# A change to a kernel

A Trainium2 kernel in raw Bass. Each change is traced through the code before it is run; then its result is given, and at the end why.

## The inputs

From the reference program:

~~~python
kernel_name = 'mk_adaln_ffn_d1_seqx_r4_936328'
_drawn_inputs = setup_inputs
def setup_inputs(seed: int=0):
    np.random.seed(seed)
    _w = jnp.asarray
    def _rec_inputs():
        import jax
        import jax.numpy as jnp
        _rk = jax.random.key(seed)
        x = -1.394e-06 + 0.9999 * jax.random.normal(jax.random.fold_in(_rk, 1), (16, 256, 512), jnp.float32)
        _lenS = 256 - jax.random.randint(jax.random.fold_in(_rk, 7), (16,), 0, max(1, 256 // 4) + 1, jnp.int32)
        _lenS2 = 256 - jax.random.randint(jax.random.fold_in(_rk, 8), (16,), 0, max(1, 256 // 4) + 1, jnp.int32)
        cond_2048 = -0.00499425 + 1.0058 * jax.random.normal(jax.random.fold_in(_rk, 11), (16, 512), jnp.float32)
        return (x, cond_2048)
    x, cond_2048 = _rec_inputs()
    def _L0_cond_setup():
        import jax, jax.numpy as jnp
        import numpy as np
        B, T, D = (16, 128, 512)
        key = jax.random.key(seed)
        k0, k1, k2, k3 = jax.random.split(key, 4)
        scale = 1.0 / np.sqrt(D)
        return {'initial_state': jax.random.normal(k0, (B, D), jnp.float32), 'inputs': jax.random.normal(k1, (B, T, D), jnp.float32), 'W_ih': jax.random.normal(k2, (D, 3 * D), jnp.float32) * scale, 'W_hh': jax.random.normal(k3, (D, 3 * D), jnp.float32) * scale, 'b_ih': jnp.zeros((3 * D,), jnp.float32), 'b_hh': jnp.zeros((3 * D,), jnp.float32)}
    _L0_cond_all = _L0_cond_setup()
    _L0_cond_in = {k: v for k, v in _L0_cond_all.items() if k in ('W_ih', 'W_hh', 'b_ih', 'b_hh')}
    del _L0_cond_all
    def _L0_ffn_setup():
        import jax, jax.numpy as jnp
        import numpy as np
        TOP_K = 2
        key = jax.random.key(seed)
        ks = jax.random.split(key, 5)
        B, T, D, E, H = (4, 512, 512, 8, 352)
        s = 1.0 / np.sqrt(D)
        sh = 1.0 / np.sqrt(H)
        return {'x': jax.random.normal(ks[0], (B, T, D), dtype=jnp.float32), 'Wg': jax.random.normal(ks[1], (E, D), dtype=jnp.float32) * s, 'W1': jax.random.normal(ks[2], (E, H, D), dtype=jnp.float32) * s, 'W2': jax.random.normal(ks[3], (E, H, D), dtype=jnp.float32) * s, 'W3': jax.random.normal(ks[4], (E, D, H), dtype=jnp.float32) * sh}
    _L0_ffn_all = _L0_ffn_setup()
    _L0_ffn_in = {k: v for k, v in _L0_ffn_all.items() if k in ('Wg', 'W1', 'W2', 'W3')}
    del _L0_ffn_all
    return {'x': x, 'cond_2048': cond_2048, 'L0_cond_W_ih': _L0_cond_in['W_ih'], 'L0_cond_W_hh': _L0_cond_in['W_hh'], 'L0_cond_b_ih': _L0_cond_in['b_ih'], 'L0_cond_b_hh': _L0_cond_in['b_hh'], 'L0_ffn_Wg': _L0_ffn_in['Wg'], 'L0_ffn_W1': _L0_ffn_in['W1'], 'L0_ffn_W2': _L0_ffn_in['W2'], 'L0_ffn_W3': _L0_ffn_in['W3']}
def setup_inputs(seed=0):
    import zlib
    import numpy as np
    out = dict(_drawn_inputs(seed))
    spreads = {'L0_cond_b_ih': (0.0, 0.1), 'L0_cond_b_hh': (0.0, 0.323)}
    factors = {'cond_2048': 3.616}
    for name, (base, spread) in spreads.items():
        noise = np.random.default_rng([zlib.crc32(name.encode()), seed]).standard_normal(out[name].shape)
        drawn = base * np.exp(spread * noise) if base else spread * noise
        out[name] = jnp.asarray(drawn.astype(out[name].dtype))
    for name, factor in factors.items():
        out[name] = (out[name] * factor).astype(out[name].dtype)
    return out
~~~

## The kernel

This version passes the check below. Parts that the changes do not touch are left out, as marked.

~~~python
from contextlib import ExitStack
import concourse.bass as bass
from concourse import mybir
F32 = mybir.dt.float32
F32R = mybir.dt.float32r
F16 = mybir.dt.float16
I32 = mybir.dt.int32
U32 = mybir.dt.uint32
ALU = mybir.AluOpType
ACT = mybir.ActivationFunctionType
AX_X = mybir.AxisListType.X
RMAX = bass.bass_isa.ReduceOp.max
P = 128
def gru_moe_kernel(nc, x_feat, x_tok, h0_feat, w_hh, b_feat, w_gate, w_units, w_inproj, out):
    CHUNKS, _, K, CHUNK_TOK = x_feat.shape
    B = h0_feat.shape[2]
    D = K * P
    M = 3 * K
    E = w_gate.shape[2]
    UNITS = w_units.shape[0]
    HE = UNITS * P // E
    WI = w_inproj.shape[0]
    MW = M // WI
    NTOK = CHUNKS * CHUNK_TOK
    T = NTOK // B
    BS = 4
    BTOK = BS * B
    UNITS_X = NTOK // P
    GS = P // B
    GROUPS = NTOK // P
    CAP = NTOK
    SLOTS = CAP // P
    DUMMY = E * SLOTS
    TILES = (2 * NTOK + E * (P - 1)) // P
    FULL = -((E * (P - 1) - 2 * NTOK) // P)
    NOBODY = 1 << 20
# ... lines 37 to 51 stand in the diff
        return (j + 7) // 2 if j < FULL else GROUPS
    BLOCKS = T // BS
    BATCH = M // 2
    def batch_at(t):
# ... lines 56 to 66 stand in the diff
        if (t + 1 - FIRST) % CYCLE == 0 and t + 1 >= FIRST:
            work += [("X", (t + 1 - FIRST) // CYCLE)]
        return work
    main = [b for t in range(T) for b in blocks(t)]
    LAST = GROUPS - 1
    tail = [("R1", LAST)]
    for j in range(MAIN_TILES, TILES + 2):
# ... lines 74 to 80 stand in the diff
            tail += [("B", j)]
        if j == MAIN_TILES:
            tail += [("R2", LAST)]
        if j - 1 < TILES:
            tail += [("T", j - 1)]
    TR_NO = {b: n for n, b in enumerate([b for b in main + tail if b[0] in ("T", "R1")
                                              or b[0] == "X" and b[1] <= MAIN_TILES])}
# ... lines 88 to 90 left out
    for b in main + tail:
# ... lines 92 to 117 left out
    with ExitStack() as ctx:
        def sb(name, shape, dt=F32):
            return ctx.enter_context(nc.sbuf_tensor(name, shape, dt))
        def ps(name, shape, dt=F32):
            return ctx.enter_context(nc.psum_tensor(name, shape, dt))
        def sem(name):
            return ctx.enter_context(nc.semaphore(name))
        ident = sb("ident", [P, P], F16)
        earlier = sb("earlier", [P, P], F16)
        ones = sb("ones", [P, P], F16)
# ... lines 128 to 137 left out
        mags = sb("mags", [P, 12])
# ... lines 139 to 156 left out
        xgt = sb("xgt", [P, 4 * D], F16)
# ... lines 158 to 163 left out
        WORK = 4 * D
        work = sb("work", [P, WORK // 4 + 2 * HE + HB * P])
# ... lines 166 to 190 left out
        top = sb("top", [P, 8])
# ... lines 192 to 200 left out
        pos_i = sb("pos_i", [P, 2], I32)
# ... lines 202 to 210 left out
        fold = sb("fold", [P, E])
        taken = sb("taken", [P, 1])
        next_v = sb("next_v", [P, E])
# ... lines 214 to 220 stand in the diff
        tsc = sb("tsc", [P, 4, 4])
        wi_sum = sb("wi_sum", [P, WI])
        wi_max_sb = sb("wi_max_sb", [P, WI])
        wi_pw = sb("wi_pw", [P, WI])
# ... lines 225 to 230 stand in the diff
        h_tok = nc.dram_tensor("h_tok", [NTOK, 2 * D], F16, kind="Internal").ap()
        meta = nc.dram_tensor("meta", [(DUMMY + 1) * P, 2], F32, kind="Internal").ap()
        gr_ps = ps("gr_ps", [P, K, 2, B])
# ... lines 234 to 238 left out
        gi_ps = ps("gi_ps", [P, 512])
        y_ps = ps("y_ps", [P, 512])
        tr_ps = ps("tr_ps", [P, 1024], F16)
        BATCH_BANKS = (gi_ps, b_ps)
        def route_ps(g):
            return a_ps if g < LAST else gi_ps
        small_loaded = sem("small_loaded")
# ... lines 246 to 252 stand in the diff
        consts = sem("consts")
        setup = sem("setup")
        whh_mag = sem("whh_mag")
        mags_summed = sem("mags_summed")
        max_ready = sem("max_ready")
        wi_mag = sem("wi_mag")
        wi_max = sem("wi_max")
        wi_scaled = sem("wi_scaled")
        wi_hi = sem("wi_hi")
# ... lines 262 to 272 stand in the diff
        gi_mm = sem("gi_mm")
        gi_taken = sem("gi_taken")
        gates_open = sem("gates_open")
# ... lines 276 to 313 left out
        def h_parts(t):
            g, s = divmod(t, GS)
            return hlog[:, g % 2, :, :, s * B:(s + 1) * B]
        def raw_in(e, w):
            if e == E - 1:
                return (place(7, RAW3, RAW3 + RAW2), place(7, 0, RAW2), work[:, 0:HB * D])[w]
            return place(RAW_SLOT[e], *((0, RAW2), (RAW2, RAW3), (RAW3, SLOT))[w])
        def split_out(e, w, i):
            at, size = ((UP1, UP2 // 2), (UP2, UP2 // 2), (UP3, HB * D))[w]
            return wexp[:, e, at + i * size:at + (i + 1) * size]
        def weights(e, w, i):
            at, size = ((UP1, UP2 // 2), (UP2, UP2 // 2), (UP3, HB * D))[w]
            return wexp[:, bass.ds(e, 1), at + i * size:at + (i + 1) * size]
# ... lines 327 to 333 stand in the diff
        def _(sp):
            def load_x(u):
                if u:
                    sp.wait_ge(x_lo, u)
# ... lines 338 to 344 stand in the diff
                    while r < (e + 1) * HE:
                        u, r0 = divmod(r, P)
                        n = min(P - r0, (e + 1) * HE - r)
                        sp.dma_start(up[:, :, r - e * HE:r - e * HE + n],
                                     w_units[u][:, w * K * P:(w + 1) * K * P].rearrange("p (c h) -> p c h", h=P)
                                     [:, :, r0:r0 + n]).then_inc(got, 16)
                        r += n
                    return
                rows = w_units.rearrange("u p n -> (u p) n")[:, 2 * K * P:3 * K * P]
                for b in range(HB):
# ... lines 355 to 365 stand in the diff
                return sp.value_load(tile_list[j:j + 1, g:g + 1], min_val=0, max_val=DUMMY)
            def load_meta(j, v):
                sp.wait_ge(meta_stored, 32 * (min(stage(j), LAST) + 1))
                if j >= RING:
                    sp.wait_ge(y_added, 16 * (j - RING + 1))
                sp.dma_start(mt[:, j % RING], meta[bass.ds(v * P, P), :]).then_inc(mt_loaded[j % RING], 16)
            def load_scales(j, v):
                if j >= 4:
                    sp.wait_ge(ffn_ops, ffn(j - 4, "DOWN_SCALE"))
                elif j == 0:
                    sp.wait_ge(prep_scale, E)
                sp.dma_start(tsc[:, j % 4], etab[:, bass.ds((v >> 5) & 7, 1), :].rearrange("p o n -> p (o n)")
# ... lines 378 to 382 left out
            def store_rows(g):
                sp.wait_ge(tr_taken, TR_NO["R1", g] + 1)
                sp.dma_start(h_tok[g * P:(g + 1) * P], xrow[:]).then_inc(h_stored, 16)
            load_x(0)
            sp.dma_start(h_now[:, 1], h0_feat).then_inc(small_loaded, 16)
            sp.dma_start(bias[:], b_feat).then_inc(small_loaded, 16)
            sp.dma_start(wg_raw[:], w_gate).then_inc(small_loaded, 16)
            for k in range(K):
                sp.dma_start(whh_raw[:, k], w_hh[:, k]).then_inc(whh_loaded[k], 16)
            for p in range(WI):
                sp.dma_start(wi_raw(p), w_inproj[p]).then_inc(wi_loaded[p], 16)
            sp.wait_ge(wi_loaded[WI - 1], 16)
# ... lines 395 to 420 stand in the diff
            G = nc.gpsimd
            n_list = [0]
            def chain(ins):
                n_list[0] += 1
                ins.then_inc(list_ops, 1)
                pool.wait_ge(list_ops, n_list[0])
            def gather(j):
                pool.wait_ge(mt_loaded[j % RING], 16 * (j // RING + 1))
                there = min(stage(j), LAST) + 1
                pool.wait_ge(h_stored, 16 * there)
                if j - 2 > MAIN_TILES:
                    pool.wait_ge(x_mm, j - 2 - MAIN_TILES)
                elif j == MAIN_TILES + 1:
                    pool.wait_ge(gi_mm, 2 * BLOCKS)
                elif j:
                    last = j - 1 if j <= MAIN_TILES else j - 2
                    pool.wait_ge(tr_mm, TR_NO["X", last] + 1)
                else:
                    pool.wait_ge(prep_mag, 3 * E)
# ... lines 440 to 443 left out
            def add_rows(j):
                pool.wait_ge(y_taken, j + 1)
                if j:
                    pool.wait_ge(y_added, 16 * j)
                else:
                    pool.wait_ge(out_ready, 16 * len(OUT_AT))
                pool.indirect_dma_start(
                    out=out, out_offset=bass.IndirectOffsetOnAxis(ap=mt[:, j % RING, 0:1].bitcast(I32), axis=0),
                    in_=ysc[y_slot(j)], in_offset=None, compute_op=ALU.add,
                    bounds_check=NTOK - 1, oob_is_err=False).then_inc(y_added, 16)
# ... lines 454 to 463 left out
            def grow(g):
# ... lines 465 to 471 left out
                else:
                    chain(G.tensor_scalar(grown, fill[:], 0.0, None, ALU.is_gt))
                for i in range(3):
                    n = 1 << i
                    chain(G.tensor_tensor(scan[:, i + 1, E:2 * E], scan[:, i, E:2 * E],
                                          scan[:, i, E - n:2 * E - n], ALU.add))
                chain(G.tensor_tensor(ahead[:], row_no[:], tiles[:], ALU.subtract))
                chain(G.tensor_scalar(mine[:], scan[:, 3, E:2 * E], ahead[:, 0:1], None, ALU.is_equal))
                chain(G.tensor_tensor(mine[:], mine[:], grown, ALU.mult))
                chain(G.tensor_tensor(fold[:], mine[:], next_v[:], ALU.mult))
                for n in (4, 2, 1):
                    chain(G.tensor_tensor(fold[:, 0:n], fold[:, 0:n], fold[:, n:2 * n], ALU.add))
                chain(G.tensor_tensor(taken[:], taken[:], fold[:, 0:1], ALU.add))
                chain(G.tensor_tensor(tiles[:], tiles[:], scan[:, 3, 2 * E - 1:2 * E], ALU.add))
# ... lines 486 to 496 stand in the diff
            chain(G.affine_select(out=square[:, 0], in_=square[:, 0], compare_op=ALU.not_equal, fill=1.0,
# ... lines 498 to 506 stand in the diff
            pool.sem_inc(filled, 1)
            for raw in [raw_in(e, 2) for e in (0, 1, 2, 7)]:
                chain(G.memset(raw[HE - (HB - 1) * P:P, (HB - 1) * D:HB * D], 0.0))
            chain(G.memset(scan[:], 0.0))
            chain(G.memset(fill[:], 0.0))
            chain(G.memset(tiles[:], 0.0))
            chain(G.memset(taken[:], float(DUMMY)))
# ... lines 514 to 531 stand in the diff
                if t % GS == 4 and t >= GS:
                    append(t // GS - 1)
                    grow(t // GS - 1)
                for j in range(TILES):
                    if t == base(j) + 7:
# ... lines 537 to 546 stand in the diff
                if j >= MAIN_TILES + 2:
                    add_rows(j - 2)
            add_rows(TILES - 2)
            add_rows(TILES - 1)
            pool.wait_ge(y_added, 16 * TILES)
        @block.scalar
        def _(act):
# ... lines 554 to 561 stand in the diff
                             accum_out=x_sum[:]).then_inc(x_mag, 1)
            def x_high(u):
                act.wait_ge(x_scaled, u + 1)
                if u:
                    act.wait_ge(gi_mm, 4 * u)
                S.activation(xs[:, 0], x_raw[:], ACT.Copy, scale=x_sc[:]).then_inc(x_hi, 1)
            def wi_magnitude(p):
                act.wait_ge(wi_loaded[p], 16)
                if p:
                    act.wait_ge(wi_mag, p)
                else:
                    act.wait_ge(whh_mag, K)
                S.activation(prep_junk, wi_raw(p), ACT.Abs, accum_out=wi_sum[:, p:p + 1]).then_inc(wi_mag, 1)
            def wi_high(p):
                act.wait_ge(wi_scaled, p + 1)
# ... lines 577 to 585 stand in the diff
                            if e == 0:
                                act.wait_ge(setup, N_SETUP)
                            if e == 2:
                                act.wait_ge(wi_lo, WI)
                            if e == 4:
                                act.wait_ge(meta_filled, 16)
                            act.wait_ge(prep_lo, 3 * e)
                        if e == E - 1:
                            act.wait_ge(prep_lo, 3 * e + i)
                        S.activation(split_out(e, w, 0), raw_in(e, w), ACT.Copy, scale=prep_sc[:, w:w + 1]
                                     ).then_inc(prep_hi, 1)
            def seed(gh, values, seeded):
                S.activation(gh[:], values.unsqueeze(2).to_broadcast([P, K, 2, B]), ACT.Copy,
                             scale=scale(SC_SEED)).then_inc(seeded, 1)
            def gi_of(t, gate):
                i, at = t // BS, t % BS * B
                if t % BS == 0:
                    act.wait_ge(gi_taken, WI * i + 2 + gate)
                return gi[:, i % 2, gate * K:(gate + 1) * K, at:at + B]
            def gru_acts(t):
                act.wait_ge(gru_ops, gru(t, "R"))
                S.activation(rs[:], rpre[:], ACT.Sigmoid, scale=scale(SC_INV)).then_inc(sig_r, 1)
# ... lines 608 to 613 left out
                S.activation(nt[:], npre[:], ACT.Tanh).then_inc(tanh_n, 1)
                act.wait_ge(gru_ops, gru(t, "Z"))
                S.activation(zs[:], zpre[:], ACT.Sigmoid, scale=scale(SC_MINUS)).then_inc(sig_z, 1)
                if t + 1 < T and (t + 1) % BS:
                    seed(gz_ps, gi_of(t + 1, 1), z_seeded)
            def gate_sigmoid(j):
# ... lines 620 to 623 left out
                S.activation(sig[:], a_ps[:, 0:HE], ACT.Sigmoid, scale=inverse(j, 0)).then_inc(sig_a, 1)
# ... lines 625 to 628 left out
            def hidden_hi(j):
# ... lines 630 to 632 left out
                S.activation(hid16[:, 0, 0:HE], hid[:], ACT.Copy, scale=hscale[:, 0:1]).then_inc(hid_hi, 1)
            def take_turned(j):
# ... lines 635 to 637 left out
                S.copy(hidT[:].rearrange("p c t -> p (c t)"), tr_ps[:, 0:2 * HB * P]).then_inc(tr_taken, 1)
            def take_x(j):
                if j:
                    act.wait_ge(b_mm, j if j <= MAIN_TILES else j - 1)
                dst = xT[x_slot(j)].rearrange("p c t -> p (c t)")
                if j <= MAIN_TILES:
                    act.wait_ge(tr_mm, TR_NO["X", j] + 1)
                    S.copy(dst, tr_ps[:]).then_inc(tr_taken, 1)
                else:
                    act.wait_ge(x_mm, j - MAIN_TILES)
                    S.copy(dst, gn_bank[:].bitcast(F16)).then_inc(x_taken, 1)
            def take_rows(g):
# ... lines 650 to 652 left out
                act.wait_ge(x_mag, min(g + 3, UNITS_X))
                S.copy(xrow[:], tr_ps[:]).then_inc(tr_taken, 1)
            def take_y(j):
                act.wait_ge(d_mm, j + 1)
                if j:
                    act.wait_ge(y_added, 16 * (j if j < MAIN_TILES else j - 1))
                S.activation(ysc[y_slot(j)], y_ps[:], ACT.Copy, scale=yscale[:, j % 2:j % 2 + 1]
                             ).then_inc(y_taken, 1)
            def probabilities(g):
                act.wait_ge(route_ops, route(g, "GAP"))
                for i in range(2):
                    S.activation(meta_sb[:, g, i, 1:2], gap[:], ACT.Sigmoid,
                                 scale=sc[:, SC_GAP + i:SC_GAP + i + 1]).then_inc(probs, 1)
            x_magnitude(0)
            for k in range(K):
# ... lines 668 to 670 left out
                S.activation(prep_junk, whh_raw[:, k], ACT.Abs, accum_out=mags[:, k:k + 1]).then_inc(whh_mag, 1)
            x_high(0)
            wi_magnitude(0)
            for p in range(1, WI):
# ... lines 675 to 680 stand in the diff
            seed(gn_ps, bhn[:], n_seeded)
            seed(gz_ps, gi_of(0, 1), z_seeded)
            for t in range(T):
                gru_acts(t)
                j, s = divmod(t - FIRST, CYCLE)
                if j >= 0:
# ... lines 687 to 690 left out
                    elif s == 1:
                        magnitude(j)
                    elif s == 2:
# ... lines 694 to 696 left out
                if t >= GS and t % GS == 2:
                    take_rows(t // GS - 1)
                if t >= GS and t % GS == 3:
# ... lines 700 to 707 stand in the diff
                if t + 1 < T and (t + 1) % BS == 0:
                    seed(gz_ps, gi_of(t + 1, 1), z_seeded)
            take_rows(LAST)
            for j in range(MAIN_TILES, TILES):
# ... lines 712 to 714 left out
                if j > MAIN_TILES:
                    take_y(j - 2)
                else:
                    probabilities(LAST)
# ... lines 719 to 725 left out
        def _(dve):
            V = nc.vector
            n_setup = [0]
            def chain(ins):
# ... lines 730 to 740 stand in the diff
                V.scalar_tensor_tensor(out=xs[:, 1], in0=x_raw[:], scalar=x_sc[:], in1=xs[:, 0],
                                       op0=ALU.mult, op1=ALU.subtract).then_inc(x_lo, 1)
            def wi_scale(p):
                dve.wait_ge(wi_max, p + 1)
                powers(wi_pw[:, p:p + 1], wi_sc[:, p:p + 1], wi_max_sb[:, p:p + 1])
                chain(V.tensor_scalar(gi_inv[:, 0, p:p + 1], wi_pw[:, p:p + 1], 2.0 ** -28, x_pw[:],
                                      ALU.mult, ALU.mult))
                dve.sem_inc(wi_scaled, 1)
            def wi_low(p):
                dve.wait_ge(wi_hi, p + 1)
                V.scalar_tensor_tensor(out=wih[:, p, 1], in0=wi_raw(p), scalar=wi_sc[:, p:p + 1], in1=wih[:, p, 0],
                                       op0=ALU.mult, op1=ALU.subtract).then_inc(wi_lo, 1)
            def take_batch(n):
                i, q = divmod(n, 2)
                dve.wait_ge(gi_mm, n + 1)
                for a in range(2):
                    p = 2 * q + a
                    m = MW * p
                    V.scalar_tensor_tensor(
                        out=gi[:, i % 2, m:m + MW],
                        in0=BATCH_BANKS[q][:, a * MW * BTOK:(a + 1) * MW * BTOK].rearrange("p (m t) -> p m t", t=BTOK),
                        scalar=gi_inv[:, i // 2 % 2, p:p + 1],
                        in1=gi_bias[:, m:m + MW].unsqueeze(2).to_broadcast([P, MW, BTOK]),
                        op0=ALU.mult, op1=ALU.add).then_inc(gi_taken, 1)
            def powers(pw, s, mag):
                chain(V.tensor_scalar(mag, mag, 2.0 ** -40, None, ALU.max))
                chain(V.tensor_scalar(pw.bitcast(I32), mag.bitcast(I32), 0x7F800000, None, ALU.bitwise_and))
                chain(V.tensor_scalar(s.bitcast(I32), pw.bitcast(I32), -1.0, float((127 + 14 + 127) << 23),
# ... lines 769 to 790 stand in the diff
                                               in1=split_out(e, w, 0), op0=ALU.mult, op1=ALU.subtract
                                               ).then_inc(prep_lo, 1)
            def gru_step(t):
                now, new = t % 2, (t + 1) % 2
                i, at = t // BS, t % BS * B
                gi_n = gi[:, i % 2, 2 * K:M, at:at + B]
# ... lines 797 to 801 left out
                def halves(dst, gh):
                    op(V.tensor_reduce(dst, gh[:].rearrange("p k a b -> p k b a"), AX_X, ALU.add))
                if t % BS == 0:
                    dve.wait_ge(gi_taken, WI * (i + 1))
# ... lines 806 to 903 left out
            chain(V.tensor_reduce(mags[:, 5:6], h_now[:, 1].rearrange("p k b -> p (k b)"), AX_X, ALU.max,
                                  apply_absolute_value=True))
            chain(V.tensor_reduce(mags[:, 6:7], wg_raw[:].rearrange("p k e -> p (k e)"), AX_X, ALU.max,
                                  apply_absolute_value=True))
# ... lines 908 to 912 left out
            dve.sem_inc(mags_summed, 1)
            dve.wait_ge(max_ready, 1)
# ... lines 915 to 929 left out
            for k in range(K):
                chain(V.tensor_scalar(whh[:, 0, k], whh_raw[:, k], scale(SC_W), None, ALU.mult))
            for k in range(K):
                chain(V.scalar_tensor_tensor(out=whh[:, 1, k], in0=whh_raw[:, k], scalar=scale(SC_W),
                                             in1=whh[:, 0, k], op0=ALU.mult, op1=ALU.subtract))
                wi_scale(k)
                if k:
                    wi_low(k - 1)
            assert n_setup[0] == N_SETUP, n_setup
# ... lines 939 to 944 stand in the diff
                    take_batch(work[1])
                j, s = divmod(t - FIRST, CYCLE)
                if j >= 0:
                    if s == 0:
                        gate(j)
                    elif s == 1:
                        hidden(j)
                    elif s == 2:
# ... lines 953 to 955 left out
                if t >= GS:
                    g, s = divmod(t - GS, GS)
                    if s == 2:
                        choose(g)
                    elif s == 3:
                        take_ranks(g)
                    elif s == 4:
# ... lines 963 to 972 stand in the diff
                hidden(j)
                if j == MAIN_TILES:
                    take_ranks(LAST)
                    positions(LAST)
# ... lines 977 to 979 left out
        def _(pe):
            def recur(t):
                h = h_parts(t - 1 if t else 2 * GS - 1)
# ... lines 983 to 1005 left out
            def project(n):
                i, q = divmod(n, 2)
                pe.wait_ge(x_lo, i // 2 + 1)
                if n >= 2:
# ... lines 1010 to 1015 stand in the diff
                    if n < 2 and b == 0:
                        pe.wait_ge(wi_lo, p + 1)
                    for c, (x_part, w_part) in enumerate(PARTS):
                        for k in range(K):
                            mm = pe.matmul(BATCH_BANKS[q][:, m * BTOK:(m + 1) * BTOK],
                                           wih[:, p, w_part, (b * K + k) * P:(b * K + k + 1) * P],
                                           xs[:, x_part, k, at:at + BTOK],
# ... lines 1023 to 1025 left out
            def expert_of(j):
                g = stage(j)
                pe.wait_ge(list_ready, g + 1)
                v = pe.value_load(tile_list[j:j + 1, g:g + 1], min_val=0, max_val=DUMMY)
                experts[j] = (v >> 5) & 7
            def up(j, w):
                if w == 0:
                    if j <= MAIN_TILES:
                        pe.wait_ge(tr_taken, TR_NO["X", j] + 1)
                    else:
                        pe.wait_ge(x_taken, j - MAIN_TILES)
                    if j:
                        pe.wait_ge(ffn_ops, ffn(j - 1, "GATE"))
                    else:
                        pe.wait_ge(prep_lo, 3 * E)
                    if ROUTED_BEFORE_A[j]:
                        pe.wait_ge(route_ops, route(ROUTED_BEFORE_A[j] - 1, "COUNT"))
                else:
                    if j:
                        pe.wait_ge(ffn_ops, ffn(j - 1, "HID"))
                    pe.wait_ge(gi_taken, 2 * (BATCH_BEFORE_B[j] + 1))
                dst = (a_ps, b_ps)[w][:, 0:HE]
                for i, (a, b) in enumerate(PARTS):
                    part = weights(experts[j], w, b).rearrange("p o (k h) -> p (o k) h", k=K)
                    for k in range(K):
                        mm = pe.matmul(dst, xT[x_slot(j)][:, a * K + k], part[:, k],
# ... lines 1052 to 1058 stand in the diff
                    dst = gn_bank[:].bitcast(F16)
                    if j - 1 > MAIN_TILES:
                        pe.wait_ge(x_taken, j - 1 - MAIN_TILES)
                elif TR_NO["X", j]:
                    pe.wait_ge(tr_taken, TR_NO["X", j])
                for c in range(2 * K):
                    mm = pe.transpose(dst[:, c * P:(c + 1) * P], xg[x_slot(j)][:, c * P:(c + 1) * P], ident[:])
                mm.then_inc(tr_mm if j <= MAIN_TILES else x_mm, 1)
            def turn_hidden(j):
# ... lines 1068 to 1070 left out
                for i in range(2):
                    for b in range(HB):
                        at = (i * HB + b) * P
# ... lines 1074 to 1087 left out
            def turn_rows(g):
# ... lines 1089 to 1094 left out
                if g == LAST:
                    pe.wait_ge(gru_ops, gru(T - 1, "H_LO"))
                    pe.wait_ge(gi_taken, WI * BLOCKS)
                h = hlog[:, g % 2]
                for i in range(2):
                    for k in range(K):
                        at = (i * K + k) * P
                        mm = pe.transpose(tr_ps[:, at:at + P], h[:, k, i], ident[:])
# ... lines 1103 to 1107 left out
                                       start=(i == 0 and k == 0), stop=(i == 1 and k == K - 1))
                mm.then_inc(score_mm, 1)
            def ranks(g):
                pe.wait_ge(route_ops, route(g, "PAIRS"))
# ... lines 1112 to 1120 stand in the diff
                elif kind == "T":
                    turn_hidden(n)
                elif kind == "X":
                    turn_x(n)
                elif kind == "D0":
                    down(n, DOWN[0:5])
                elif kind == "D1":
                    down(n, DOWN[5:9])
                elif kind == "R1":
                    turn_rows(n)
                elif kind == "R2":
# ... lines 1132 to 1147 left out
def kernel(x, cond_2048, L0_cond_W_ih, L0_cond_W_hh, L0_cond_b_ih, L0_cond_b_hh,
# ... lines 1149 to 1154 left out
    B, T, D = x.shape
    K, M = D // P, 3 * D // P
    E, H, _ = np.asarray(L0_ffn_W1).shape
    STEPS, WI = 32, 4
    CHUNKS, TOK = T // STEPS, STEPS * B
# ... lines 1160 to 1190 left out
~~~

## The check

Each version is built for the chip and then run in the instruction-level simulator with its race detector on. The run must end, and the outputs must be finite and agree with the reference within bounds. A version can fail by a data race, a semaphore race, a deadlock, NaN or inf, wrong values, a read of memory that it has not written, or a refusal by the build. The simulator fills memory that was never written with NaN and refuses most reads of bytes that still belong to an earlier tile.

## Change 1, to the kernel above

~~~diff
--- before.py
+++ after.py
@@ -37,15 +37,15 @@
     HB = 3
     PARTS = ((0, 0), (0, 1), (1, 0))
     assert GS == 8 and E == 8 and HE == 352 and TILES == 71 and FULL == 57
-    FIRST = 48
+    FIRST = 52
     CYCLE = 4
     MAIN_TILES = (T - FIRST) // CYCLE
-    MAG_AT = (0, 4, 8, 13, 17, 23, 27, 37)
+    MAG_AT = tuple((5 * e, 5 * e + 1, 5 * e + 2) for e in range(7)) + ((41, 42, 38),)
+    HIGH_AT = tuple((5 * e + 5, 5 * e + 6, 5 * e + 7) for e in range(7)) + ((45, 47, 49),)
+    ORDER = ((0, 1, 2),) * 7 + ((1, 0, 2),)
     RAW_SLOT = (7, 6, 5, 6, 7, 6, 7, 7)
     RAW_AFTER = {3: 1, 4: 0, 5: 3, 6: 4, 7: 6}
-    ORDER = ((0, 1, 2),) * 7 + ((1, 0, 2),)
-    SPLIT_STEP = (1,) * 7 + (2,)
-    OUT_AT = (10, 18, 29, 38)
+    OUT_AT = (12, 22, 32, 42)
     def base(j):
         return FIRST + CYCLE * j
     def stage(j):
@@ -56,11 +56,17 @@
         i, s = divmod(t, BS)
         return [("G", 2 * (i + 1) + s - 2)] if s >= 2 and i + 1 < BLOCKS else []
     def blocks(t):
-        work = batch_at(t)
+        work = [("P1", e) for e in range(E) if t == max(MAG_AT[e]) + 1]
+        work += [("P2", e) for e in range(E) if t == max(MAG_AT[e]) + 2]
+        if t // GS + 1 < UNITS_X and t % GS < 2:
+            work += [("X1" if t % GS == 0 else "X2", t // GS + 1)]
+        work += batch_at(t)
         j, s = divmod(t - FIRST, CYCLE)
         if j >= 0:
             before = [("T", j - 1)], [("D0", j - 1)], [("D1", j - 1)], []
             work += ([("A", j)], [("B", j)], [], [])[s] + (before[s] if j else [])
+        if t >= FIRST - 3 and s == 1:
+            work += [("E", j + 1)]
         g, s = divmod(t - GS, GS)
         if g >= 0 and s in (2, 3):
             work += [("R1" if s == 2 else "R2", g)]
@@ -74,7 +80,7 @@
         if j < TILES:
             tail += [("A", j)]
         if j + 1 < TILES:
-            tail += [("X", j + 1)]
+            tail += [("E", j + 1), ("X", j + 1)]
         if j - 2 >= MAIN_TILES - 1:
             tail += [("D0", j - 2), ("D1", j - 2)]
         if j < TILES:
@@ -214,7 +220,10 @@
         tiles = sb("tiles", [P, 1])
         tile_list = sb("tile_list", [P, GROUPS + 1], I32)
         prep_sum = sb("prep_sum", [P, 3])
-        prep_max_sb = sb("prep_max_sb", [P, 3])
+        prep_bits = sb("prep_bits", [P, 3], I32)
+        prep_exp = sb("prep_exp", [P, 3], F16)
+        prep_top = sb("prep_top", [P, 1])
+        prep_diag = sb("prep_diag", [P, 3], F16)
         prep_pw = sb("prep_pw", [P, 3])
         prep_sc = sb("prep_sc", [P, 3])
         etab = sb("etab", [P, E, 4])
@@ -225,6 +234,10 @@
         wi_sc = sb("wi_sc", [P, WI])
         x_sum = sb("x_sum", [P, 1])
         x_max_sb = sb("x_max_sb", [P, 1])
+        x_bits = sb("x_bits", [P, 1], I32)
+        x_exp = sb("x_exp", [P, 1], F16)
+        x_top = sb("x_top", [P, 1])
+        x_diag = sb("x_diag", [P, 1], F16)
         x_pw = sb("x_pw", [P, 1])
         x_sc = sb("x_sc", [P, 1])
         gi_inv = sb("gi_inv", [P, 2, WI])
@@ -246,7 +259,7 @@
         whh_loaded = [sem(f"whh_loaded_{k}") for k in range(K)]
         x_loaded = sem("x_loaded")
         wi_loaded = [sem(f"wi_loaded_{p}") for p in range(WI)]
-        raw_loaded = [sem(f"raw_loaded_{e}") for e in range(E)]
+        raw_loaded = [[sem(f"raw_loaded_{e}_{w}") for w in range(3)] for e in range(E)]
         filled = sem("filled")
         meta_filled = sem("meta_filled")
         out_ready = sem("out_ready")
@@ -262,11 +275,18 @@
         wi_lo = sem("wi_lo")
         x_mag = sem("x_mag")
         x_max = sem("x_max")
+        x_measured = sem("x_measured")
+        x_turned = sem("x_turned")
+        x_topped = sem("x_topped")
+        x_spread = sem("x_spread")
         x_scaled = sem("x_scaled")
         x_hi = sem("x_hi")
         x_lo = sem("x_lo")
         prep_mag = sem("prep_mag")
-        prep_max = sem("prep_max")
+        prep_measured = sem("prep_measured")
+        prep_turned = sem("prep_turned")
+        prep_topped = sem("prep_topped")
+        prep_spread = sem("prep_spread")
         prep_scale = sem("prep_scale")
         prep_hi = sem("prep_hi")
         prep_lo = sem("prep_lo")
@@ -327,7 +347,12 @@
         def wi_raw(p):
             n = MW * K * P
             return spare[:, 2 * SLOT + p * n:2 * SLOT + (p + 1) * n]
-        RAW_DMAS = [16 * (2 * (((e + 1) * HE - 1) // P - e * HE // P + 1) + HB) for e in range(E)]
+        RAW_DMAS = [[16 * n for n in (u, u, HB)] for u in
+                    (((e + 1) * HE - 1) // P - e * HE // P + 1 for e in range(E))]
+        TURNED = y_ps[0:3, 0:P]
+        SPREAD = y_ps[:, P:P + 3]
+        X_TURNED = gi_ps[0:1, BATCH * BTOK:BATCH * BTOK + P]
+        X_SPREAD = gi_ps[:, 0:1]
         N_BIAS, N_CONSTS, N_SETUP = 2, 21, 64
         block = ctx.enter_context(nc.Block())
         @block.sync
@@ -338,7 +363,7 @@
                 c, at = divmod(u * P, CHUNK_TOK)
                 sp.dma_start(x_raw[:], x_feat[c][:, :, at:at + P]).then_inc(x_loaded, 16)
             def load_units(e, w):
-                got = raw_loaded[e]
+                got = raw_loaded[e][w]
                 if w < 2:
                     up = raw_in(e, w).rearrange("p (k h) -> p k h", k=K)
                     r = e * HE
@@ -355,11 +380,18 @@
                     n = min(P, HE - b * P)
                     sp.dma_start(raw_in(e, 2)[0:n, b * D:(b + 1) * D],
                                  rows[e * HE + b * P:e * HE + b * P + n]).then_inc(got, 16)
-            def load_raw(e):
-                if e in RAW_AFTER:
-                    sp.wait_ge(prep_lo, 3 * (RAW_AFTER[e] + 1))
-                for w in range(3):
-                    load_units(e, w)
+            def load_raw(t):
+                for e, before in RAW_AFTER.items():
+                    for w in range(3):
+                        if e < E - 1 and t == HIGH_AT[before][w] + 2:
+                            sp.wait_ge(prep_lo, 3 * before + w + 1)
+                            load_units(e, w)
+                        elif e == E - 1 and w < 2 and t == HIGH_AT[before][2] + 2:
+                            sp.wait_ge(prep_lo, 3 * (before + 1))
+                            load_units(e, w)
+                        elif e == E - 1 and w == 2 and t == MAG_AT[before][2] + 1:
+                            sp.wait_ge(prep_mag, 3 * (before + 1))
+                            load_units(e, w)
             def tile_of(j):
                 g = stage(j)
                 sp.wait_ge(list_ready, g + 1)
@@ -395,26 +427,26 @@
             load_x(1)
             sp.wait_ge(consts, 2)
             for e in range(3):
-                load_raw(e)
+                for w in range(3):
+                    load_units(e, w)
             sp.wait_ge(filled, 1)
             sp.dma_start(meta.rearrange("(p n) c -> p (n c)", p=P), filler[:]).then_inc(meta_filled, 16)
             for t in range(T):
-                for e, before in RAW_AFTER.items():
-                    if t == MAG_AT[before] + 8:
-                        load_raw(e)
+                if t % GS == 6 and t // GS + 2 < UNITS_X:
+                    load_x(t // GS + 2)
+                load_raw(t)
                 if t in OUT_AT:
                     n = NTOK // len(OUT_AT)
                     i = OUT_AT.index(t)
                     sp.dma_start(out[i * n:(i + 1) * n], x_tok[i * n:(i + 1) * n]).then_inc(out_ready, 16)
-                if t % GS == 6 and t // GS + 2 < UNITS_X:
-                    load_x(t // GS + 2)
                 if t % GS == 3 and t >= GS:
                     store_rows(t // GS - 1)
                 for j in range(TILES):
                     if t == base(j) - 6:
                         take_up(j)
-            store_rows(LAST)
             for j in range(MAIN_TILES + 2, TILES):
+                if stage(j) == LAST and stage(j - 1) < LAST:
+                    store_rows(LAST)
                 take_up(j)
         @block.gpsimd
         def _(pool):
@@ -486,11 +518,6 @@
                 chain(G.tensor_tensor(tiles[:], tiles[:], scan[:, 0, 2 * E:2 * E + 1], ALU.add))
                 chain(G.tensor_tensor(next_v[:], next_v[:], grown, ALU.add))
                 G.tensor_copy(tile_list[:, g:g + 1], taken[:]).then_inc(list_ready, 1)
-            def most_of_x(u):
-                pool.wait_ge(x_mag, u + 1)
-                if u:
-                    pool.wait_ge(x_scaled, u)
-                G.partition_all_reduce(x_max_sb[:], x_sum[:], P, RMAX).then_inc(x_max, 1)
             chain(G.memset(square[:, 0], 0.0))
             chain(G.memset(square[:, 1], 1.0))
             chain(G.iota(row_i[:], pattern=[[0, 1]], base=0, channel_multiplier=1))
@@ -498,9 +525,6 @@
                                   base=0, pattern=[[-1, P]], channel_multiplier=1))
             G.affine_select(out=square[:, 1], in_=square[:, 1], compare_op=ALU.is_gt, fill=0.0,
                             base=0, pattern=[[1, P]], channel_multiplier=-1).then_inc(consts, 1)
-            most_of_x(0)
-            pool.wait_ge(mags_summed, 1)
-            G.partition_all_reduce(mags[:, 7:10], mags[:, 4:7], P, RMAX).then_inc(max_ready, 1)
             chain(G.memset(filler[:], 0.0))
             chain(G.iota(filler[:].rearrange("p (n c) -> p n c", c=2)[:, :, 0:1].bitcast(I32),
                          pattern=[[0, DUMMY + 1], [0, 1]], base=NOBODY, channel_multiplier=0))
@@ -514,18 +538,14 @@
             chain(G.iota(meta_sb[:, :, :, 0:1].rearrange("p g i c -> p g (i c)").bitcast(I32),
                          pattern=[[P, GROUPS], [0, 2]], base=0, channel_multiplier=1))
             pool.sem_inc(consts, 1)
+            pool.wait_ge(x_mag, 1)
+            G.partition_all_reduce(x_max_sb[:], x_sum[:], P, RMAX).then_inc(x_max, 1)
+            pool.wait_ge(mags_summed, 1)
+            G.partition_all_reduce(mags[:, 7:10], mags[:, 4:7], P, RMAX).then_inc(max_ready, 1)
             for p in range(WI):
                 pool.wait_ge(wi_mag, p + 1)
                 G.partition_all_reduce(wi_max_sb[:, p:p + 1], wi_sum[:, p:p + 1], P, RMAX).then_inc(wi_max, 1)
             for t in range(T):
-                for e in range(E):
-                    if t == MAG_AT[e] + 2:
-                        pool.wait_ge(prep_mag, 3 * (e + 1))
-                        if e:
-                            pool.wait_ge(prep_scale, e)
-                        G.partition_all_reduce(prep_max_sb[:], prep_sum[:], P, RMAX).then_inc(prep_max, 1)
-                if t % GS == 1 and t // GS + 1 < UNITS_X:
-                    most_of_x(t // GS + 1)
                 for j in range(TILES):
                     if t == base(j) - 4:
                         gather(j)
@@ -537,10 +557,10 @@
                         add_rows(j)
             gather(MAIN_TILES + 1)
             gather(MAIN_TILES + 2)
+            add_rows(MAIN_TILES - 1)
             append(LAST)
             grow(LAST)
             grow(GROUPS)
-            add_rows(MAIN_TILES - 1)
             for j in range(MAIN_TILES, TILES):
                 if j + 3 < TILES:
                     gather(j + 3)
@@ -554,8 +574,10 @@
             S = nc.scalar
             def x_magnitude(u):
                 act.wait_ge(x_loaded, 16 * (u + 1))
-                if u:
-                    act.wait_ge(x_max, u)
+                if u > 1:
+                    act.wait_ge(x_measured, u - 1)
+                elif u:
+                    act.wait_ge(x_max, 1)
                 if u >= 3:
                     act.wait_ge(h_stored, 16 * (u - 2))
                 S.activation(xrow[:, 0:K * P], x_raw[:].rearrange("p k t -> p (k t)"), ACT.Abs,
@@ -577,9 +599,20 @@
                 S.activation(wih[:, p, 0], wi_raw(p), ACT.Copy, scale=wi_sc[:, p:p + 1]).then_inc(wi_hi, 1)
             def prep(t):
                 for e in range(E):
-                    s = t - MAG_AT[e]
-                    i, off = divmod(s - 4, SPLIT_STEP[e])
-                    if 0 <= i < 3 and off == 0:
+                    if t in MAG_AT[e]:
+                        w = MAG_AT[e].index(t)
+                        act.wait_ge(raw_loaded[e][w], RAW_DMAS[e][w])
+                        if e:
+                            act.wait_ge(prep_measured, e)
+                        if t:
+                            act.wait_ge(prep_mag, sum(a < t for at in MAG_AT for a in at))
+                        else:
+                            act.wait_ge(wi_mag, WI)
+                        raw = raw_in(e, w)
+                        S.activation(xgt[:, 0:raw.shape[1]], raw, ACT.Abs, accum_out=prep_sum[:, w:w + 1]
+                                     ).then_inc(prep_mag, 1)
+                    if t in HIGH_AT[e]:
+                        i = HIGH_AT[e].index(t)
                         w = ORDER[e][i]
                         act.wait_ge(prep_scale, e + 1)
                         if i == 0:
@@ -675,6 +708,7 @@
                 wi_magnitude(p)
                 wi_high(p - 1)
             wi_high(WI - 1)
+            x_magnitude(1)
             act.wait_ge(setup, N_SETUP)
             act.wait_ge(gates_open, 1)
             seed(gr_ps, gi_of(0, 0), r_seeded)
@@ -700,8 +734,8 @@
                     probabilities(t // GS - 1)
                 if t >= FIRST - 1 and s == CYCLE - 1:
                     take_x(j + 1)
-                if t % GS == 0 and t // GS + 1 < UNITS_X:
-                    x_magnitude(t // GS + 1)
+                if t % GS == 6 and t // GS + 2 < UNITS_X:
+                    x_magnitude(t // GS + 2)
                 if t % GS == 4 and t // GS + 1 < UNITS_X:
                     x_high(t // GS + 1)
                 prep(t)
@@ -730,11 +764,34 @@
                 n_setup[0] += 1
                 ins.then_inc(setup, 1)
                 dve.wait_ge(setup, n_setup[0])
+            def exponents(bits, exp, sums):
+                chain(V.tensor_scalar(bits, sums.bitcast(I32), 0x7F800000, None, ALU.bitwise_and))
+                return V.tensor_scalar(exp, bits, 2.0 ** -23, 87.0, ALU.mult, ALU.max)
+            def largest(top, diag, turned, n):
+                chain(V.tensor_reduce(top[0:n], turned, AX_X, ALU.max))
+                return V.tensor_scalar(diag[0:n, 0:n], ident[0:n, 0:n], top[0:n, 0:1], None, ALU.mult)
+            def scales(pw, s, spread):
+                chain(V.tensor_scalar(pw.bitcast(I32), spread, 2.0 ** 23, None, ALU.mult))
+                chain(V.tensor_scalar(s.bitcast(I32), spread, -(2.0 ** 23), float((127 + 14 + 127) << 23),
+                                      ALU.mult, ALU.add))
+            def x_measure(u):
+                dve.wait_ge(x_mag, u + 1)
+                if u > 1:
+                    dve.wait_ge(x_turned, u - 1)
+                exponents(x_bits[:], x_exp[:], x_sum[:]).then_inc(x_measured, 1)
+            def x_largest(u):
+                dve.wait_ge(x_turned, u)
+                if u > 1:
+                    dve.wait_ge(x_spread, u - 1)
+                largest(x_top, x_diag, X_TURNED, 1).then_inc(x_topped, 1)
             def x_scale(u):
-                dve.wait_ge(x_max, u + 1)
-                powers(x_pw[:], x_sc[:], x_max_sb[:])
                 if u:
+                    dve.wait_ge(x_spread, u)
+                    scales(x_pw[:], x_sc[:], X_SPREAD)
                     chain(V.tensor_scalar(gi_inv[:, u % 2], wi_pw[:], 2.0 ** -28, x_pw[:], ALU.mult, ALU.mult))
+                else:
+                    dve.wait_ge(x_max, 1)
+                    powers(x_pw[:], x_sc[:], x_max_sb[:])
                 dve.sem_inc(x_scaled, 1)
             def x_low(u):
                 dve.wait_ge(x_hi, u + 1)
@@ -769,22 +826,25 @@
                                       ALU.mult, ALU.add))
             def prep(t):
                 for e in range(E):
-                    s = t - MAG_AT[e]
-                    if 0 <= s < 3:
-                        dve.wait_ge(raw_loaded[e], RAW_DMAS[e])
-                        V.tensor_reduce(prep_sum[:, s:s + 1], raw_in(e, s), AX_X, ALU.max,
-                                        apply_absolute_value=True).then_inc(prep_mag, 1)
-                    if s == 3:
-                        dve.wait_ge(prep_max, e + 1)
+                    s = t - max(MAG_AT[e])
+                    if s == 0:
+                        dve.wait_ge(prep_mag, 3 * (e + 1))
+                        exponents(prep_bits[:], prep_exp[:], prep_sum[:]).then_inc(prep_measured, 1)
+                    elif s == 1:
+                        dve.wait_ge(prep_turned, e + 1)
+                        largest(prep_top, prep_diag, TURNED, 3).then_inc(prep_topped, 1)
+                    elif s == 2:
+                        dve.wait_ge(prep_spread, e + 1)
                         if e:
                             dve.wait_ge(prep_hi, 3 * e)
-                        powers(prep_pw[:], prep_sc[:], prep_max_sb[:])
+                            dve.wait_ge(prep_lo, 3 * e)
+                        scales(prep_pw[:], prep_sc[:], SPREAD)
                         chain(V.tensor_scalar(etab[:, e, 0:2], prep_pw[:, 0:2], 2.0 ** -14, scale(SC_IH),
                                               ALU.mult, ALU.mult))
                         V.tensor_scalar(etab[:, e, 2:4], prep_pw[:, 2:3].to_broadcast([P, 2]), 2.0 ** -28, None,
                                         ALU.mult).then_inc(prep_scale, 1)
-                    i, off = divmod(s - 5, SPLIT_STEP[e])
-                    if 0 <= i < 3 and off == 0:
+                    if t - 1 in HIGH_AT[e]:
+                        i = HIGH_AT[e].index(t - 1)
                         w = ORDER[e][i]
                         dve.wait_ge(prep_hi, 3 * e + i + 1)
                         V.scalar_tensor_tensor(out=split_out(e, w, 1), in0=raw_in(e, w), scalar=prep_sc[:, w:w + 1],
@@ -939,6 +999,7 @@
             wi_low(WI - 1)
             take_batch(0)
             take_batch(1)
+            x_measure(1)
             for t in range(T):
                 gru_step(t)
                 for work in batch_at(t):
@@ -963,10 +1024,14 @@
                         positions(g)
                 prep(t)
                 if t // GS + 1 < UNITS_X:
-                    if t % GS == 3:
+                    if t % GS == 0:
+                        x_largest(t // GS + 1)
+                    elif t % GS == 1:
                         x_scale(t // GS + 1)
                     elif t % GS == 5:
                         x_low(t // GS + 1)
+                    elif t % GS == 7 and t // GS + 2 < UNITS_X:
+                        x_measure(t // GS + 2)
             choose(LAST)
             for j in range(MAIN_TILES, TILES):
                 gate(j)
@@ -1010,6 +1075,8 @@
                     pe.wait_ge(gi_taken, 2 * (n - 1))
                 if q and n > 1 and B_BEFORE_BATCH[n]:
                     pe.wait_ge(ffn_ops, ffn(B_BEFORE_BATCH[n] - 1, "HID"))
+                if n >= 2 and not q and (i + 1) // 2 < UNITS_X:
+                    pe.wait_ge(x_scaled, (i + 1) // 2 + 1)
                 at = i % 2 * BTOK
                 for m in range(BATCH):
                     p, b = divmod(q * BATCH + m, MW)
@@ -1052,7 +1119,6 @@
                                        start=(i == 0 and k == 0), stop=(i == 2 and k == K - 1))
                 mm.then_inc((a_mm, b_mm)[w], 1)
             def turn_x(j):
-                expert_of(j)
                 pe.wait_ge(x_gathered[j % 2], 16 * (j // 2 + 1))
                 dst = tr_ps[:]
                 if j > MAIN_TILES:
@@ -1112,9 +1178,34 @@
                 pe.matmul(route_ps(g)[:, 0:E], earlier[:], pairs[:], start=True, stop=True)
                 pe.matmul(route_ps(g)[:, E:2 * E], ones[:], pairs[:], start=True, stop=True
                           ).then_inc(rank_mm, 1)
+            def turn_exponents(e):
+                pe.wait_ge(prep_measured, e + 1)
+                if e:
+                    pe.wait_ge(prep_scale, e)
+                pe.matmul(TURNED, prep_exp[:], ident[:], start=True, stop=True).then_inc(prep_turned, 1)
+            def spread_exponents(e):
+                pe.wait_ge(prep_topped, e + 1)
+                pe.matmul(SPREAD, ones[0:3, :], prep_diag[0:3, :], start=True, stop=True).then_inc(prep_spread, 1)
+            def turn_x_exponent(u):
+                pe.wait_ge(x_measured, u)
+                pe.wait_ge(gi_taken, 8 * u - 6)
+                pe.matmul(X_TURNED, x_exp[:], ident[:], start=True, stop=True).then_inc(x_turned, 1)
+            def spread_x_exponent(u):
+                pe.wait_ge(x_topped, u)
+                pe.matmul(X_SPREAD, ones[0:1, :], x_diag[0:1, :], start=True, stop=True).then_inc(x_spread, 1)
             def run(work):
                 kind, n = work[0], work[1]
-                if kind == "A":
+                if kind == "P1":
+                    turn_exponents(n)
+                elif kind == "P2":
+                    spread_exponents(n)
+                elif kind == "X1":
+                    turn_x_exponent(n)
+                elif kind == "X2":
+                    spread_x_exponent(n)
+                elif kind == "E":
+                    expert_of(n)
+                elif kind == "A":
                     up(n, 0)
                 elif kind == "B":
                     up(n, 1)
~~~

### Trace

1. Hunks in order.
 - FIRST 48→52; MAIN_TILES becomes (256-52)/4 = 51; new MAG_AT, HIGH_AT, OUT_AT.
 - blocks() and the tail gain P1, P2, X1, X2 and E.
 - New small buffers: prep_bits/exp/top/diag and x_bits/exp/top/diag.
 - raw_loaded is split per part; new measured/turned/topped/spread semaphores.
 - TURNED and SPREAD lie in y_ps, X_TURNED and X_SPREAD in gi_ps.
 - SP: load_raw per part, load_x first, store_rows(LAST) later.
 - Pool: the per-step all-reduces go, the initial ones move down, add_rows(M-1) moves up.
 - Act: prep magnitudes as Abs sums; x_magnitude moves to t%8==6.
 - DVE: exponents, largest, scales. PE: four small matmuls, a wait in project, expert_of moved.

2. Arithmetic. `exponents` masks 0x7F800000, multiplies by 2^-23 and takes max with 87, which is 127-40, the old floor 2^-40. Values up to 254 are exact in F16. The first matmul, prep_exp [128,3] against ident, gives [3,128]; the max over X gives top[0:3]. diag = ident[0:3,0:3]*top, and ones[0:3]ᵀ·diag puts the three maxima on every partition. `scales` gives pw = e·2^23 and s = (268-e)·2^23, exact in fp32 and equal to the old `powers`. K=1 for x works alike.

3. Does a sum in place of a maximum harm accuracy or overflow? A sum bounds the maximum. A row of 1408 values with a spread near 0.044 has magnitudes that sum to about 50, so s = 2^9 and a weight is about 22; hi is normal, and lo, at most 2^-7 for such a weight, rests on an F16 grid of 2^-18 or finer. `etab` uses the same pw. No loss that matters. The junk output is 1408 or 1536 wide in xgt's 2048. Its later user, gather(0), waits `prep_mag, 3 * E`.

4. Prep schedule. e=0: Abs at t=0,1,2; DVE s=0 at 2; P1 at 3, where DVE also runs largest; P2 at 4, then scales; high at 5,6,7; lo at 6,7,8. e=1: Abs at 5, waiting prep_measured 1, so prep_sum has been read. Scales for e=1 at t=9 wait prep_hi 3 and prep_lo 3, lo at 6-8: met. Last, e=7: Abs w2 at 38, w0 at 41, w1 at 42, with prep_mag waits 21, 22, 23. DVE s=0 at 42, scales at 44, high at 45,47,49, lo at 46,48,50. Tile 0 starts at 52 and waits prep_lo 24.

5. Buffer reuse in that chain. prep_exp is rewritten only after DVE waited prep_turned; prep_diag only after prep_spread. TURNED is rewritten after `prep_scale, e`, and SPREAD is written after prep_topped, which follows the chained read of TURNED. PE and DVE thus never meet in y_ps. The first D block, which uses y_ps, comes at t=57.

6. Raw loads. e=3 after e=1: t=12,13,14 with prep_lo 4,5,6; Abs at 15. e=4 after e=0: t=7,8,9. e=5 after e=3: 22-24, used at 25. e=6 after e=4: 27-29, used at 30. e=7: w2 into `work` at 33 after prep_mag 21 (Act t=32); w0 and w1 at 39 after prep_lo 21, covering all of slot 7's old parts. The counts (u,u,HB) match the loops of load_units, each on its own semaphore. Unwritten bytes? The tail rows 96:128 of the third column block come from the memsets before `consts`, which SP waits for. What else lives in `work` then is left out.

7. x chain. Act x_magnitude(1) stands before the loop, waiting x_loaded 32 and x_max 1. DVE x_measure(1) follows take_batch(1). t=0: X1 u=1 waits gi_taken 2, exactly batch 0. t=8: u=2 waits 10; the last gi_ps batch is n=4, whose count is 2·5=10. t=240: u=31 waits 242; n=120 gives 242. Each names the newest gi_ps batch.

8. Can the next batch overwrite a live X_SPREAD? n=2 at t=2 waits x_scaled 2, given at t=1. n=6 at t=10 waits 3, given at t=9. i=62 waits 32, i=63 skips. X_TURNED is columns 384:512, ending the bank exactly. `start=True` clears bits in the bank, but no group is open there, as batches run whole.

9. x_sc is overwritten by x_scale(u) after x_low(u-1) read it. The path x_lo u → load_x(u) → x_loaded → x_mag → x_measured → x_turned → x_spread orders it explicitly. x_diag and x_exp have waits on x_spread and x_turned. gi_inv slot u%2 last served unit u-2, whose batches are taken.

10. xrow. x_magnitude(3) at t=14 waits h_stored 16, from store_rows(0) at SP t=11. take_rows(0) at t=10 waits x_mag 3, given at t=6. At t=6 SP issues load_x(2) ahead of the raw loads, waiting x_lo 2 from DVE t=5. No cycle.

11. Pool prologue. The reduces now follow the memsets. The printed pool lines there wait only on their own list_ops, so x_max still arrives and load_x(1) proceeds. The assert N_SETUP stands before x_measure, and x_scale(0) keeps its chained operations. Where `filler` lies is left out; Act's meta_filled wait at e==4 suggests expert 4's space.

12. Experts. E0 at t=49, X0 at 51, A0 at 52. E51 at t=253, A51 in the tail; tail E(j+1) covers 52 on. Every A and D has its expert read first. list_ready for stage(51)=29 comes at t=244.

13. Tail with M=51. SP main reaches take_up(52) at t=254; its tail starts at 53. Gathers in the main loop reach 51, then 52 and 53; add_rows in main reaches 49, then 50. Does add_rows(50) before append(LAST) block? It needs D(50) in PE tail j=52, preceded by E53 (stage 30, grown at t=252) and X53 (gather 53 issued earlier). R2 of LAST is in j=51. No wait returns to append(LAST). E55, the first of stage 31, comes at j=54.

14. store_rows(LAST) follows take_up(54). Its load_meta waits an earlier add_rows; RING is not shown, but for RING of 4 this is add_rows(50), already ahead of append and gather(54). The first gather needing h_stored of 32 groups is 55, issued after 54. The tail runs on. x_slot and y_slot definitions are left out; their printed waits are all in terms of MAIN_TILES.

15. Operand rules. VectorE reads one PSUM input at a time and writes SBUF; matmul inputs are F16 at partition 0; output is fp32 within one bank, as the Trainium skill on PSUM asks. Who writes `ones` is not printed. ident and ones reach PE after DVE's setup chain if DVE makes or awaits them.

16. Weighing. No fault was found in the printed lines. The riskiest access is the PE write of X_TURNED and X_SPREAD into gi_ps between batches; it is closed by `pe.wait_ge(gi_taken, 8 * u - 6)` and the x_scaled wait in project. Residual doubt is the hidden slot functions under the odd MAIN_TILES and a hidden overlap of filler. The forecast is a pass.

Verdict before the run: it passes the check (chance of passing: 82 in 100).

### Result

The version passed the check.

## Why change 1 passed

A near version deadlocked:

~~~text
DeadlockException: Deadlock detected!
simulate(): machine quiescent with 5 timeline(s) still parked — deadlock:
  Core 0: ACT waits for SP, SP waits for DVE, DVE waits for ACT.
  Core 0: ACT is stuck at I-4959 (EventSemaphore, just before kernel.py:581): x_loaded (Sem105) is 32 and must be >= 48. SP I-114 (DMACopy, kernel.py:364) would add 16, but comes 6 instructions after I-106, where SP is stuck; 29 more instructions would add to it.
  Core 0: SP is stuck at I-106 (DMACopy, kernel.py:373): prep_lo (Sem163) is 1 and must be >= 2. DVE I-9792 (TensorScalarPtr, kernel.py:848) would add 1, but comes 12 instructions after I-9772, where DVE is stuck; 22 more instructions would add to it.
[cut]
~~~

From that version to this one:

~~~diff
--- before.py
+++ after.py
@@ -381,13 +381,16 @@
                     sp.dma_start(raw_in(e, 2)[0:n, b * D:(b + 1) * D],
                                  rows[e * HE + b * P:e * HE + b * P + n]).then_inc(got, 16)
-            def load_raw(e):
-                for w in ORDER[RAW_AFTER[e]] if e in RAW_AFTER and e < E - 1 else (2, 1, 0):
-                    if e in RAW_AFTER and e < E - 1:
-                        sp.wait_ge(prep_lo, 3 * RAW_AFTER[e] + w + 1)
-                    elif e == E - 1:
-                        sp.wait_ge(prep_lo, 3 * (RAW_AFTER[e] + (w < 2)))
-                        if w == 2:
-                            sp.wait_ge(prep_mag, 3 * (E - 1))
-                    load_units(e, w)
+            def load_raw(t):
+                for e, before in RAW_AFTER.items():
+                    for w in range(3):
+                        if e < E - 1 and t == HIGH_AT[before][w] + 2:
+                            sp.wait_ge(prep_lo, 3 * before + w + 1)
+                            load_units(e, w)
+                        elif e == E - 1 and w < 2 and t == HIGH_AT[before][2] + 2:
+                            sp.wait_ge(prep_lo, 3 * (before + 1))
+                            load_units(e, w)
+                        elif e == E - 1 and w == 2 and t == MAG_AT[before][2] + 1:
+                            sp.wait_ge(prep_mag, 3 * (before + 1))
+                            load_units(e, w)
             def tile_of(j):
                 g = stage(j)
@@ -425,17 +428,16 @@
             sp.wait_ge(consts, 2)
             for e in range(3):
-                load_raw(e)
+                for w in range(3):
+                    load_units(e, w)
             sp.wait_ge(filled, 1)
             sp.dma_start(meta.rearrange("(p n) c -> p (n c)", p=P), filler[:]).then_inc(meta_filled, 16)
             for t in range(T):
-                for e, before in RAW_AFTER.items():
-                    if t == HIGH_AT[before][0] + 1:
-                        load_raw(e)
+                if t % GS == 6 and t // GS + 2 < UNITS_X:
+                    load_x(t // GS + 2)
+                load_raw(t)
                 if t in OUT_AT:
                     n = NTOK // len(OUT_AT)
                     i = OUT_AT.index(t)
                     sp.dma_start(out[i * n:(i + 1) * n], x_tok[i * n:(i + 1) * n]).then_inc(out_ready, 16)
-                if t % GS == 6 and t // GS + 2 < UNITS_X:
-                    load_x(t // GS + 2)
                 if t % GS == 3 and t >= GS:
                     store_rows(t // GS - 1)
~~~

The tight place is the SP queue at `t == 6`. Act runs `x_magnitude(2)` there, which waits for `x_loaded` 48, before its own `prep(t)` issues the second high part of expert 0. SP now issues `load_x(2)` first; it waits only for `x_lo` 2, which DVE gives at t=5. The first raw load of expert 4 comes at `t == HIGH_AT[before][w] + 2`, that is t=7, and waits for `prep_lo` 1, given at t=6.

In the near version `if t == HIGH_AT[before][0] + 1:` called `load_raw(4)` at t=6, ahead of `load_x`, and one call waited for `prep_lo` 1, 2 and 3. The message shows SP I-106 at `prep_lo` 1 of 2, Act I-4959 at `x_loaded` 32 of 48, and the load that would help, I-114, six instructions behind I-106. DVE gives `prep_lo` 2 at t=7, but it is stuck 12 instructions earlier on Act, which stands before the high part that this needs. The cycle is SP, DVE, Act.

The rule comes from the code and the message: one queue issues in order, so a wait placed before a load holds that load back. Both the per-part timing and the moved `load_x` bear on it. The cure by either one alone was not run.

The trace in hindsight. Step 10 decided it: "At t=6 SP issues load_x(2) ahead of the raw loads, waiting x_lo 2 from DVE t=5." Step 6 supplied the other half, raw loads of expert 4 at 7, 8 and 9, after DVE's low parts at 6, 7 and 8. Steps 11 (`filler`), 14 (`RING`, slot functions) and 15 (`ones`) rested on left-out lines or a guess; the simulator pass settles those doubts for the checker, not for a chip.

To carry over. When loads that wait on late results share an issuing queue with a load that another engine needs in the same step, place each wait at the step after its producer and issue the needed load first. Then follow the awaited semaphore back through every engine for a cycle.
